# A change to a kernel

A Trainium2 kernel in raw Bass. Each change is traced through the code before it is run; then its result is given, and at the end why.

## The inputs

From the reference program:

~~~python
kernel_name = 'mk_seq_preln_d1_jaxref_r8_426b5c'
~~~

The reference program's inputs, by name, type and shape:

~~~text
L0_attn_x: float32 [4, 1024, 128]
L0_attn_Wq: float32 [128, 768]
L0_attn_Wk: float32 [128, 768]
L0_attn_Wv: float32 [128, 192]
L0_attn_Wb: float32 [128, 6]
L0_attn_Wa: float32 [128, 6]
L0_attn_A_log: float32 [6]
L0_attn_dt_bias: float32 [6]
L0_attn_conv_q: float32 [768, 4]
L0_attn_conv_k: float32 [768, 4]
L0_attn_conv_v: float32 [192, 4]
L0_attn_Wg: float32 [128, 192]
L0_attn_norm_w: float32 [32]
L0_attn_Wo: float32 [192, 128]
L0_ffn_Wqkv: float32 [6, 128, 3072]
L0_ffn_q_scale: float32 [6, 64]
L0_ffn_k_scale: float32 [6, 64]
L0_ffn_Wo: float32 [6, 1024, 128]
L0_ffn_ln_g: float32 [6, 128]
L0_ffn_ln_b: float32 [6, 128]
L0_ffn_W1: float32 [6, 128, 682]
L0_ffn_b1: float32 [6, 682]
L0_ffn_W2: float32 [6, 341, 128]
L0_ffn_b2: float32 [6, 128]
~~~

## The kernel

This version passes the check below. Parts that the changes do not touch are left out, as marked.

~~~python
from contextlib import ExitStack
import numpy as np
import concourse.bass as bass
from concourse import mybir
ALU = mybir.AluOpType
ACT = mybir.ActivationFunctionType
AX = mybir.AxisListType
F32 = mybir.dt.float32
BF16 = mybir.dt.bfloat16
P = 128
NB = 4
L = 1024
NT = L // P
# ... lines 14 to 23 left out
DEPTH, HEADS, DH, WIN = 6, 16, 64, 32
# ... lines 25 to 34 left out
GELU = "gelu_and_others"
# ... lines 36 to 45 left out
UNITS = 2 * NT * DEPTH
# ... lines 47 to 50 left out
NIT = UNITS * UP
LEAD = 7
# ... lines 53 to 75 left out
        banks = whole.enter_context(nc.psum_tensor("banks", [P, 8, 512], F32))
# ... lines 77 to 92 left out
def delta_layer(nc, sbuf, names, p, y, msk, ident, ones, cst, c, cols, load_done, init_done,
# ... lines 94 to 96 left out
    with ExitStack() as ctx:
# ... lines 98 to 192 left out
        for t in range(-1, NT + 1):
            attend, behind, ahead = 0 <= t < NT, t >= 1, t + 1 < NT
            LAST_LN, NEXT_LN = 1, 1 + behind
            with nc.Block(no_gpsimd_drain=True) as block:
# ... lines 197 to 399 left out
                def _(a):
                    link = linker(a, act_step)
                    def square(n):
                        a.wait_ge(xc_ready, n)
                        a.activation(lsq[:], xc[:], ACT.Square).then_inc(lnsq_ready, 1)
# ... lines 405 to 421 left out
                    a.preload_act_table_set(LN_EXP)
                    if not attend:
                        if ahead:
                            take_x()
                            square(NEXT_LN)
                            rstd(NEXT_LN, p[6])
                        if behind:
                            inverse_o()
                            take_o()
                            square(LAST_LN)
# ... lines 432 to 453 left out
                    for n in range(NCH + PRE):
                        if behind and n == 4:
                            take_o()
                        if behind and n == 10:
                            square(LAST_LN)
# ... lines 459 to 470 left out
                    a.preload_act_table_set(LN_EXP)
# ... lines 472 to 518 left out
                    for pair in range(H1 // 2):
                        more = pair + 1 < H1 // 2
                        for i in range(1, LEVELS):
# ... lines 522 to 527 left out
                            if ahead and not more:
                                if i == 1:
                                    take_x()
                                elif i == 3:
                                    square(NEXT_LN)
# ... lines 533 to 784 left out
def turns(g):
    U = g // 4 + 1
    if U >= UNITS or U < 0 or g + 4 < 0:
# ... lines 788 to 790 left out
def local_layers(nc, sbuf, names, p, banks, y, msk, ident, c, cols, key_mask, rot, weights):
    C_EPS, C_ZERO, C_NORM, C_NSC = cols
    mean_m = msk[:, M_MEAN, :]
    out_bank, turn_bank = p[3], p[2]
    sc = banks[:, 4:6, 0:NB * 2 * WIN]
    sc_in = sc.rearrange("p h (b n) -> p h b n", b=NB)
    pv = banks[:, 6:8, 0:NB * DV1].rearrange("p h (b n) -> p h b n", b=NB)
    with ExitStack() as ctx:
        def sb(name, shape, dt=F32):
            return sbuf(ctx, name, shape, dt)
        w = sb("w2s", [P, WCOLS])
        tabs = sb("tabs", [P, NT, 4, DH])
        kmask = sb("kmask", [P, 2, 2 * WIN], BF16)
        idb = sb("idb", [P, P], BF16)
        kx = sb("kx", [P, NP2, NB, KX])
        qt = sb("qt", [P, NP2, C])
        v_tok = sb("v_tok", [P, 3, 2, HU, DV1])
        v2 = sb("v2", [P, 2, NB, NW, UP * DV1])
        xs = sb("xs", [P, 2, C])
        sq = sb("sq2", [P, 2, C])
        prod = sb("prod", [P, 2, 2, HU, DH])
        turn = sb("turn", [P, ROTS, HU, DH])
        ss = sb("ss", [P, 2, NB, HU])
        lns = sb("lns", [P, NB, HU])
        rs = sb("rs2", [P, 2, NB, HU])
        e = sb("e", [P, 2, NB, 2, 2 * WIN])
        pt = sb("pt", [P, 2, C])
        att = sb("att", [P, 2, NB, 2, DH])
        ot = sb("ot2", [P, 3, C])
        mx = sb("mx", [P, 2, NB])
        rc = sb("rc", [P, 2, NB])
        y1 = sb("y1", [P, NB, 1 + P])
        xf = sb("xf", [P, C])
        xc = sb("xc2", [P, C])
        hid = msk[:, M_OFF:M_OFF + FC * NB, :].rearrange("p (i b) n -> p i (b n)", b=NB)
        w_init, init_ready = names("w_init", "init_ready")
        wq_loaded, wo_loaded, w1_loaded, ws_loaded, tab_loaded = names(
            "wq_loaded", "wo_loaded", "w1_loaded", "ws_loaded", "tab_loaded")
        (tab_ready, xs_ready, a_done, a_free0, a_free1, sq_done, red_done, ln_done, stat_done,
         add_done, rot_done, t_done, t_taken, kept, vd0, vd1, v_moved, scores_ready, max_done,
         sub_done, exp_done, pv_done, rc_done, att_done, o_done, res_done, xf_ready, sq1_ready,
         lnv_done, rstd_ready, xn_ready, carry_done, xm_done) = names(
            "tab2_ready", "xs2_ready", "a_done", "a_free0", "a_free1", "sq2_done", "red_done", "ln2_done",
            "stat_done", "add_done", "rot_done", "t_done", "t_taken", "kept", "vd0", "vd1", "v_moved",
            "scores_ready", "max_done", "sub_done", "exp_done", "pv_done", "rc_done", "att_done",
            "o2_done", "res_done", "xf_ready", "sq1_ready", "lnv_done", "rstd2_ready", "xn2_ready",
            "carry_done", "xm_done")
        a_free, vd = (a_free0, a_free1), (vd0, vd1)
        def vec(i, n=P):
            return w[0:n, W_VEC + i:W_VEC + i + 1]
        a_use, t_use = {}, {}
        for g in range(FIRST, LAST):
            feed, order = g + LEAD < NIT, turns(g)
            for n in range(2):
                if feed:
                    a_use["x", g, n] = len(a_use)
            if feed:
                a_use["x", g, 2] = len(a_use)
            for name in ffn_products(g):
                a_use["c", g // 8 - 1, name] = len(a_use)
            if order:
                t_use[order[0]] = len(t_use)
                t_use[order[1]] = len(t_use)
            if 0 <= g < NIT:
                t_use["p", g] = len(t_use)
            if 0 <= g - 1 < NIT:
                t_use["att", g - 1] = len(t_use)
        def item(g, n):
            U, i = (g + LEAD) // 4, (g + LEAD) % 4
            return (U, 2 * i + n) if n < 2 else (U, 8 + i)
        def item_use(U, i):
# ... lines 862 to 867 stand in the diff
            @block.sync
            def _(sp):
                sp.dma_start(sq[:, 0, 0:4 * WIN], key_mask).then_inc(w_init, 16)
                sp.dma_start(tabs[:], rot).then_inc(w_init, 16)
                sp.dma_start(w[:], weights[0]).then_inc(w_init, 16)
                sp.wait_ge(w_init, 48)
            @block.vector
            def _(v):
                for ap in (y[:, :, 0:1], kx[:], v2[:], y1[:], qt[:]):
                    v.memset(ap, 0.0)
                v.memset(v_tok[:], 1.0)
                v.tensor_copy(idb[:], ident).then_inc(init_ready, 1)
                v.wait_ge(w_init, 48)
                v.tensor_copy(kmask[:].rearrange("p t n -> p (t n)"), sq[:, 0, 0:4 * WIN]).then_inc(init_ready, 1)
                v.tensor_tensor(tabs[:].rearrange("p t i d -> p t (i d)"),
                                tabs[:].rearrange("p t i d -> p t (i d)"),
                                over_batches(w[:, W_S:W_S + 4 * DH], NT), ALU.mult).then_inc(init_ready, 1)
                v.wait_ge(init_ready, 3)
        nc.all_engine_barrier(sems_to_clear=range(w_init.num, init_ready.num + 1))
        def heads_cols(ap, h):
            return ap[:, 0:3 * INNER].rearrange("p (k h n) -> p k h n", k=3, h=2)[:, :, h, :]
        def all_layers():
            with nc.Block(no_gpsimd_drain=True) as block:
                @block.sync
                def _(sp):
                    for U in range(UNITS):
                        h, layer, u = U % 2, U // LU, U % LU
                        if U >= 2:
                            sp.wait_ge(pv_done, 4 * (U - 1))
                            for x in range(2):
                                sp.dma_start(v2[x * 64:x * 64 + WIN, h, :, 0, :],
                                             v2[x * 64 + WIN:(x + 1) * 64, h, :, NW - 1, :]).then_inc(v_moved, 16)
                            sp.wait_ge(v_moved, 32 * (U - 1))
                        for i in range(2):
                            for b in (2 * i, 2 * i + 1):
                                n = item_use(U, 8 + b)
                                sp.wait_ge(a_free[n % 2], n // 2 + 1)
                            slot, to = (2 * U + i) % 3, slice(2 * i, 2 * i + 2)
                            for x in range(2):
                                src = v_tok[:, slot, :, x * UP:(x + 1) * UP, :].rearrange("p b h d -> p b (h d)")
                                sp.dma_start(v2[x * 64 + WIN:(x + 1) * 64, h, to, 0, :], src[0:WIN, :, :])\
                                    .then_inc(vd[h], 16)
                                for m in range(1, NW):
                                    sp.dma_start(v2[x * 64:(x + 1) * 64, h, to, m, :],
                                                 src[(m - 1) * WIN:(m + 1) * WIN, :, :]).then_inc(vd[h], 16)
                        if layer + 1 < DEPTH and u >= LU - 2:
                            sp.wait_ge(a_done, item_use(U, 11) + 1)
                            sp.dma_start(heads_cols(w, h), heads_cols(weights[layer + 1], h)).then_inc(wq_loaded, 16)
                        if layer and u == 0:
                            sp.wait_ge(o_done, NP2 * NT * layer - 4)
                            sp.dma_start(w[:, W_O:W_O + 4 * P], weights[layer, :, W_O:W_O + 4 * P])\
                                .then_inc(wo_loaded, 16)
                        if layer and u == 1:
                            sp.wait_ge(o_done, NP2 * NT * layer)
                            sp.dma_start(w[:, W_O + 4 * P:W_2], weights[layer, :, W_O + 4 * P:W_2])\
                                .then_inc(wo_loaded, 16)
                        if layer and u == 2:
                            n = a_use["c", NT * layer - 1, "down"]
                            sp.wait_ge(a_free[n % 2], n // 2 + 1)
                            sp.dma_start(w[:, W_1:W_O], weights[layer, :, W_1:W_O]).then_inc(w1_loaded, 16)
                            sp.dma_start(w[:, W_2:], weights[layer, :, W_2:]).then_inc(w1_loaded, 16)
                        if layer + 1 < DEPTH and u == 2:
                            if layer:
                                sp.wait_ge(tab_ready, NT * layer)
                            sp.dma_start(w[:, W_S:W_1], weights[layer + 1, :, W_S:W_1]).then_inc(ws_loaded, 16)
                        if U >= 3 and u % 2 and (U - 3) // 2 < TILES - NT:
                            t = (U - 3) // 2
                            sp.wait_ge(red_done, 16 * (t + 1))
                            sp.dma_start(tabs[:, t % NT, :, :], rot[:, t % NT, :, :]).then_inc(tab_loaded, 16)
                    sp.wait_ge(vd0, VDMA * UNITS // 2)
                    sp.wait_ge(vd1, VDMA * UNITS // 2)
                    sp.wait_ge(v_moved, 32 * (UNITS - 2))
                    sp.wait_ge(wq_loaded, 32 * (DEPTH - 1))
                    sp.wait_ge(wo_loaded, 32 * (DEPTH - 1))
                    sp.wait_ge(w1_loaded, 32 * (DEPTH - 1))
                    sp.wait_ge(ws_loaded, 16 * (DEPTH - 1))
                    sp.wait_ge(tab_loaded, 16 * (TILES - NT))
                @block.tensor
                def _(pe):
# ... lines 947 to 952 stand in the diff
                    def project(g, n):
                        U, i = item(g, n)
                        t, h, kind, b = U // 2, U % 2, i // 4, i % 4
                        use = a_use["x", g, n]
                        if i == 0:
                            pe.wait_ge(xs_ready, 2 * t + 2)
                            if U >= LU and U % LU < 2:
                                pe.wait_ge(wq_loaded, 32 * (U // LU - 1) + 16 * (U % LU + 1))
                        bank_free(use)
                        at = (W_K, W_Q, W_V)[kind] + h * 512
                        pe.matmul(a_bank(use), xs[:, t % 2, b * P:(b + 1) * P], w[:, at:at + 512],
                                  start=True, stop=True).then_inc(a_done, 1)
                    def scores(g):
                        U, j, t = g // 4, (g // 4 % 2) * 4 + g % 4, g // 8
                        pe.wait_ge(t_taken, t_use["q", U, 3] + 1)
                        if g:
                            pe.wait_ge(sub_done, g)
                        kind = min(t % NT, 1)
                        for n in range(NW):
                            for h in range(2):
                                r = slice(h * DH, (h + 1) * DH)
                                at = h * DH + min(n, 1) * WIN
                                pe.matmul(blocks(sc[n * WIN:(n + 1) * WIN, h, :]), idb[r, at:at + WIN],
                                          kmask[r, kind:kind + 1, :].to_broadcast([DH, NB, 2 * WIN]),
                                          start=True, stop=False, skip_group_check=True)
                        for b in range(NB):
                            for n in range(NW):
                                for h in range(2):
                                    r = slice(h * DH, (h + 1) * DH)
                                    last = pe.matmul(
                                        sc[n * WIN:(n + 1) * WIN, h, b * 2 * WIN:(b + 1) * 2 * WIN],
                                        qt[r, j, b * P + n * WIN:b * P + (n + 1) * WIN],
                                        kx[r, j, b, n * WIN:(n + 2) * WIN],
                                        start=False, stop=True, skip_group_check=True)
                        last.then_inc(scores_ready, 1)
                    def turn_heads(r):
                        kind, U, b = r
                        seq = U * 8 + (4 if kind == "q" else 0) + b
                        pe.wait_ge(rot_done, seq + 1)
                        turn_free(t_use[r])
                        src = turn[:, seq % ROTS, :, :].rearrange("p h d -> p (h d)")
                        for i in range(UP):
                            last = pe.transpose(turn_bank[:, i * P:(i + 1) * P], src[:, i * P:(i + 1) * P], ident)
                        last.then_inc(t_done, 1)
                    def turn_probs(g):
                        pe.wait_ge(exp_done, g + 1)
                        turn_free(t_use["p", g])
                        for b in range(NB):
                            last = pe.transpose(turn_bank[:, b * P:(b + 1) * P],
                                                e[:, g % 2, b, :, :].rearrange("p h n -> p (h n)"), ident)
                        last.then_inc(t_done, 1)
                    def values(g):
                        U, i = g // 4, g % 4
                        h2, t = U % 2, U // 2
                        pe.wait_ge(t_taken, t_use["p", g] + 1)
                        if i == 0:
                            pe.wait_ge(vd[h2], VDMA * (t + 1))
                            if t:
                                pe.wait_ge(v_moved, 32 * (U - 1))
                        if g:
                            pe.wait_ge(att_done, g)
                        for b in range(NB):
                            for n in range(NW):
                                for h in range(2):
                                    r = slice(h * DH, (h + 1) * DH)
                                    last = pe.matmul(
                                        pv[n * WIN:(n + 1) * WIN, h, b, :],
# ... lines 1020 to 1025 left out
                        turn_free(t_use["att", g])
                        for b in range(NB):
                            last = pe.transpose(turn_bank[:, b * P:(b + 1) * P],
                                                att[:, g % 2, b, :, :].rearrange("p h n -> p (h n)"), ident)
                        last.then_inc(t_done, 1)
                    def output(g):
                        j = g % NP2
                        pe.wait_ge(t_taken, t_use["att", g] + 1)
                        layer, i = g // (NP2 * NT), g % (NP2 * NT)
                        if layer and i in (0, 4):
                            pe.wait_ge(wo_loaded, 32 * (layer - 1) + 16 * (i // 4 + 1))
                        if j == 0 and g:
                            pe.wait_ge(res_done, g // 8)
                        pe.matmul(out_bank, w[:, W_O + j * P:W_O + (j + 1) * P], ot[:, g % 3, :],
                                  start=(j == 0), stop=(j == NP2 - 1)).then_inc(o_done, 1)
                    def ffn(t, name):
                        n = a_use["c", t, name]
                        bank_free(n)
                        if name == "mean":
                            pe.wait_ge(xf_ready, 2 * t + 2)
                            pe.matmul(a_bank(n), mean_m, xf[:], start=True, stop=True).then_inc(a_done, 1)
                        elif name == "var":
                            pe.wait_ge(sq1_ready, t + 1)
                            pe.matmul(a_bank(n), mean_m, hid[:, 0, :], start=True, stop=True).then_inc(a_done, 1)
                        elif name == "down":
                            for i in range(FC):
                                m = a_use["c", t, ("lin", i)]
                                pe.wait_ge(a_free[m % 2], m // 2 + 1)
                                r = FROWS[i]
                                last = pe.matmul(a_bank(n), w[0:r, W_2 + i * P:W_2 + (i + 1) * P], hid[0:r, i, :],
                                                 start=(i == 0), stop=(i == FC - 1))
                            last.then_inc(a_done, 1)
                        else:
                            which, i = name
                            pe.wait_ge(xn_ready, t + 1)
                            if t >= NT and t % NT == 0:
                                pe.wait_ge(w1_loaded, 32 * (t // NT))
                            r = FROWS[i]
                            at = W_1 + i * P + (FF if which == "gate" else 0)
                            pe.matmul(a_bank(n)[0:r, :], w[:, at:at + r], xf[:], start=True, stop=True)\
                                .then_inc(a_done, 1)
                    for g in range(FIRST, LAST):
                        feed, attend, behind = g + LEAD < NIT, 0 <= g < NIT, 0 <= g - 1 < NIT
                        order = turns(g)
                        if attend:
                            scores(g)
                        if 0 <= g - 2 < NIT:
                            output(g - 2)
                        if order:
                            turn_heads(order[0])
                        if feed:
                            project(g, 0)
                        if order:
                            turn_heads(order[1])
                        if feed:
                            project(g, 1)
                        if behind:
                            values(g - 1)
                        if attend:
                            turn_probs(g)
                        if feed:
                            project(g, 2)
                        if behind:
                            turn_att(g - 1)
                        for name in ffn_products(g):
                            ffn(g // 8 - 1, name)
                @block.scalar
                def _(a):
                    def square(g, n):
                        U, i = item(g, n)
                        use = a_use["x", g, n]
                        a.wait_ge(a_done, use + 1)
                        if i < 8:
                            r = U * 8 + i
                            if r >= 2:
                                a.wait_ge(red_done, r - 1)
                            a.activation(sq[:, r % 2, :], a_bank(use), ACT.Square).then_inc(sq_done, 1)
                        else:
                            b = i - 8
                            W = U - 2 if b < 2 else U - 1
                            if W >= 0:
                                a.wait_ge(vd[W % 2], VDMA * (W // 2 + 1))
                            a.activation(v_tok[:, (2 * U + b // 2) % 3, b % 2, :, 0:DH],
                                         a_bank(use).rearrange("p (h d) -> p h d", h=HU), ACT.Copy)\
                                .then_inc(a_free[use % 2], 1)
                    def inverse_norms(q):
                        a.wait_ge(red_done, 4 * q + 4)
                        a.activation(lns[:], ss[:, q % 2, :, :], ACT.Ln, scale=2.0 ** LN_SHIFT,
                                     bias=c(C_NORM)).then_inc(ln_done, 1)
                        a.wait_ge(ln_done, q + 1)
                        if q >= 2:
                            a.wait_ge(rot_done, 4 * q - 4)
                        a.activation(rs[:, q % 2, :, :], lns[:], ACT.Exp, scale=-0.5, bias=c(C_NSC))\
                            .then_inc(stat_done, 1)
                    def take_heads(r):
                        kind, U, b = r
                        h = U % 2
                        a.wait_ge(t_done, t_use[r] + 1)
                        if U >= 2:
                            a.wait_ge(scores_ready, 4 * (U - 1))
                        src = turn_bank.rearrange("p (i n) -> p i n", i=UP)
                        if kind == "k":
                            if U >= 2:
                                a.wait_ge(kept, U - 1)
                            a.activation(kx[:, h * UP:(h + 1) * UP, b, WIN:KX], src, ACT.Copy).then_inc(t_taken, 1)
                        else:
                            a.activation(qt[:, h * UP:(h + 1) * UP, b * P:(b + 1) * P], src, ACT.Copy)\
                                .then_inc(t_taken, 1)
                    def take_probs(g):
                        a.wait_ge(t_done, t_use["p", g] + 1)
                        if g >= 2:
                            a.wait_ge(pv_done, g - 1)
                        a.activation(pt[:, g % 2, :], turn_bank, ACT.Copy).then_inc(t_taken, 1)
                    def take_att(g):
                        a.wait_ge(t_done, t_use["att", g] + 1)
                        if g >= 3:
                            a.wait_ge(o_done, g - 2)
                        a.activation(ot[:, g % 3, :], turn_bank, ACT.Copy).then_inc(t_taken, 1)
                    def exponents(g):
                        a.wait_ge(sub_done, g + 1)
                        a.activation(e[:, g % 2, :, :, :], e[:, g % 2, :, :, :], ACT.Exp, scale=QK_SCALE)\
                            .then_inc(exp_done, 1)
                    def ffn(t, k):
                        if k == 2:
                            n = a_use["c", t, "mean"]
                            a.wait_ge(a_free[n % 2], n // 2 + 1)
                            if t:
                                n = a_use["c", t - 1, "down"]
                                a.wait_ge(a_done, n + 1)
                            a.activation(hid[:, 0, :], xc[:], ACT.Square).then_inc(sq1_ready, 1)
                        elif k == 3:
                            n = a_use["c", t, "var"]
                            a.wait_ge(a_done, n + 1)
                            a.activation(hid[:, 1, :], a_bank(n), ACT.Ln, bias=c(C_EPS))\
                                .then_inc(a_free[n % 2], 1)
                            a.wait_ge(a_free[n % 2], n // 2 + 1)
                            a.activation(hid[:, 2, :], hid[:, 1, :], ACT.Exp, scale=-0.5).then_inc(rstd_ready, 1)
                        elif k == 5:
                            if t >= NT and t % NT == 0:
                                a.wait_ge(w1_loaded, 32 * (t // NT))
                            a.wait_ge(xn_ready, t + 1)
                            for i in range(FC):
                                n = a_use["c", t, ("gate", i)]
                                a.wait_ge(a_done, n + 1)
                                a.activation(hid[0:FROWS[i], i, :], a_bank(n)[0:FROWS[i], :], ACT.Gelu,
                                             bias=vec(V_GATE + i, FROWS[i])).then_inc(a_free[n % 2], 1)
                            a.preload_act_table_set(LN_EXP)
                    a.preload_act_table_set(LN_EXP)
                    for g in range(FIRST, LAST):
                        feed, attend, behind = g + LEAD < NIT, 0 <= g < NIT, 0 <= g - 1 < NIT
                        order, U = turns(g), (g + LEAD) // 4
                        if order:
                            take_heads(order[0])
                        if attend:
                            exponents(g)
                        if feed:
                            square(g, 0)
                        if order:
                            take_heads(order[1])
                        if feed:
                            square(g, 1)
                        if 8 <= g and g % 8 == 5:
                            a.preload_act_table_set(GELU)
                        if attend:
                            take_probs(g)
                        if feed:
                            square(g, 2)
                        if behind:
                            take_att(g - 1)
                        if feed and (g + LEAD) % 2:
                            inverse_norms(2 * U + (g + LEAD) % 4 // 2)
                        if 8 <= g:
                            ffn(g // 8 - 1, g % 8)
                @block.gpsimd
                def _(gp):
                    def swapped_sum(U, i):
                        r = U * 8 + i
                        use = item_use(U, i)
                        gp.wait_ge(a_free[use % 2], use // 2 + 1)
                        if r >= ROTS:
                            m = r - ROTS
                            gp.wait_ge(t_done, t_use["kq"[m // 4 % 2], m // 8, m % 4] + 1)
                        halves = "p h (s d) -> p h s d"
                        gp.tensor_tensor(turn[:, r % ROTS, :, :].rearrange(halves, s=2),
                                         prod[:, r % 2, 0, :, :].rearrange(halves, s=2),
                                         prod[:, r % 2, 1, :, :].rearrange(halves, s=2)[:, :, ::-1, :],
                                         ALU.add).then_inc(add_done, 1)
                    def normalise(U, i):
                        r, q, b = U * 8 + i, U * 2 + i // 4, i % 4
                        gp.wait_ge(stat_done, q + 1)
                        gp.wait_ge(add_done, r + 1)
                        gp.tensor_tensor(turn[:, r % ROTS, :, :], turn[:, r % ROTS, :, :],
                                         along(rs[:, q % 2, b, :], DH), ALU.mult).then_inc(rot_done, 1)
                    for i in range(4):
                        swapped_sum(0, i)
                    for half in range(2 * UNITS):
                        U, i = half // 2, half % 2 * 4
                        N, m = (half + 1) // 2, (half + 1) % 2 * 4
                        more = half + 1 < 2 * UNITS
                        normalise(U, i)
                        normalise(U, i + 1)
                        if more:
                            swapped_sum(N, m)
                        normalise(U, i + 2)
                        normalise(U, i + 3)
                        if more:
                            for n in range(1, 4):
                                swapped_sum(N, m + n)
                @block.vector
                def _(v):
                    def rotate(g, n):
                        U, i = item(g, n)
                        use = a_use["x", g, n]
# ... lines 1239 to 1245 stand in the diff
                        v.tensor_tensor(prod[:, r % 2, :, :, :],
                                        a_bank(use).rearrange("p (h d) -> p h d", h=HU).unsqueeze(1)
                                        .to_broadcast([P, 2, HU, DH]),
                                        tabs[:, t % NT, which, :].unsqueeze(2).to_broadcast([P, 2, HU, DH]),
                                        ALU.mult).then_inc(a_free[use % 2], 1)
                    def sums(g, n):
                        U, i = item(g, n)
# ... lines 1253 to 1258 stand in the diff
                        h = U % 2
                        v.wait_ge(scores_ready, 4 * (U - 1))
                        front = kx[:, h * UP:(h + 1) * UP, :, 0:WIN]
                        if U % LU < 2:
                            v.memset(front, 0.0).then_inc(kept, 1)
                        else:
                            v.tensor_copy(front, kx[:, h * UP:(h + 1) * UP, :, P:KX]).then_inc(kept, 1)
                    def shifted_in(t):
                        half, at = P // 2, t % NT * P
                        if t >= NT:
                            n = a_use["c", t - NT, "down"]
                            v.wait_ge(a_free[n % 2], n // 2 + 1)
                        if t >= 2:
                            v.wait_ge(a_done, item_use(2 * t - 3, 11) + 1)
                        v.tensor_copy(blocks(xs[0:half, t % 2, :]), y[0:half, :, at + 1:at + 1 + P])\
                            .then_inc(xs_ready, 1)
                        v.tensor_copy(blocks(xs[half:P, t % 2, :]), y[half:P, :, at:at + P]).then_inc(xs_ready, 1)
                    def shifted_scores(g):
                        v.wait_ge(scores_ready, g + 1)
                        v.tensor_reduce(mx[:], sc_in, AX.X, ALU.max).then_inc(max_done, 1)
                        v.wait_ge(max_done, g + 1)
                        if g >= 2:
                            v.wait_ge(t_done, t_use["p", g - 2] + 1)
                        v.tensor_tensor(e[:, g % 2, :, :, :].rearrange("p b h n -> p h b n"), sc_in,
                                        mx[:].unsqueeze(3).to_broadcast([P, 2, NB, 2 * WIN]), ALU.subtract)\
                            .then_inc(sub_done, 1)
                    def normalise(g):
                        v.wait_ge(pv_done, g + 1)
                        v.reciprocal(rc[:].unsqueeze(3), pv[:, :, :, DH:DH + 1]).then_inc(rc_done, 1)
                        v.wait_ge(rc_done, g + 1)
                        if g >= 2:
                            v.wait_ge(t_done, t_use["att", g - 2] + 1)
                        v.tensor_tensor(att[:, g % 2, :, :, :].rearrange("p b h n -> p h b n"), pv[:, :, :, 0:DH],
                                        rc[:].unsqueeze(3).to_broadcast([P, 2, NB, DH]), ALU.mult)\
                            .then_inc(att_done, 1)
                    def scale_table(t):
                        v.wait_ge(ws_loaded, 16 * (t // NT + 1))
                        v.wait_ge(tab_loaded, 16 * (t + 1))
                        tile = tabs[:, t % NT, :, :].rearrange("p i d -> p (i d)")
                        v.tensor_tensor(tile, tile, w[:, W_S:W_1], ALU.mult).then_inc(tab_ready, 1)
                    def carry(t):
                        if t % NT:
                            v.tensor_copy(y1[:, :, 0:1], y1[:, :, P:P + 1]).then_inc(carry_done, 1)
                        else:
                            v.memset(y1[:, :, 0:1], 0.0).then_inc(carry_done, 1)
                    def ffn(t, k):
                        at = t % NT * P + 1
                        if k == 0:
                            carry(t)
                            v.wait_ge(o_done, 8 * t + 8)
                            v.wait_ge(carry_done, t + 1)
                            v.tensor_tensor(y1[:, :, 1:1 + P], blocks(out_bank), y[:, :, at:at + P],
                                            ALU.add).then_inc(res_done, 1)
                        elif k == 1:
                            v.wait_ge(res_done, t + 1)
                            half = P // 2
                            v.tensor_copy(blocks(xf[0:half, :]), y1[0:half, :, 1:1 + P]).then_inc(xf_ready, 1)
                            v.tensor_copy(blocks(xf[half:P, :]), y1[half:P, :, 0:P]).then_inc(xf_ready, 1)
                        elif k == 2:
                            n = a_use["c", t, "mean"]
                            v.wait_ge(a_done, n + 1)
                            v.wait_ge(xf_ready, 2 * t + 2)
                            v.tensor_tensor(xc[:], xf[:], a_bank(n), ALU.subtract).then_inc(a_free[n % 2], 1)
                        elif k == 4:
                            v.wait_ge(rstd_ready, t + 1)
                            v.tensor_tensor(xc[:], xc[:], hid[:, 2, :], ALU.mult).then_inc(xm_done, 1)
                            v.wait_ge(xm_done, t + 1)
                            if t >= NT and t % NT == 0:
                                v.wait_ge(w1_loaded, 32 * (t // NT))
                            v.tensor_scalar(xf[:], xc[:], vec(V_G), vec(V_B), ALU.mult, ALU.add)\
                                .then_inc(xn_ready, 1)
                        elif k == 6:
                            for i in range(FC):
                                n, r = a_use["c", t, ("lin", i)], FROWS[i]
                                m = a_use["c", t, ("gate", i)]
                                v.wait_ge(a_done, n + 1)
                                v.wait_ge(a_free[m % 2], m // 2 + 1)
                                v.scalar_tensor_tensor(hid[0:r, i, :], a_bank(n)[0:r, :], vec(V_A + i, r),
                                                       hid[0:r, i, :], ALU.add, ALU.mult)\
                                    .then_inc(a_free[n % 2], 1)
                        elif k == 7:
                            n = a_use["c", t, "down"]
                            v.wait_ge(a_done, n + 1)
                            v.scalar_tensor_tensor(y[:, :, at:at + P], blocks(a_bank(n)), vec(V_B2),
                                                   y1[:, :, 1:1 + P], ALU.add, ALU.add).then_inc(a_free[n % 2], 1)
                    shifted_in(0)
                    for g in range(FIRST, LAST):
                        feed, attend, U = g + LEAD < NIT, 0 <= g < NIT, g // 4 + 1
                        if g % 4 == 0 and 2 <= U < UNITS:
                            keep_keys(U)
                        if attend:
# ... lines 1350 to 1360 stand in the diff
                        if 8 <= g and g % 8 in (1, 2, 4, 6, 7):
                            ffn(g // 8 - 1, g % 8)
                        if g % 8 == 5 and g // 8 + 2 < TILES:
                            shifted_in(g // 8 + 2)
                        if g % 8 == 3 and 0 <= g // 8 - 1 < TILES - NT:
                            scale_table(g // 8 - 1)
            nc.all_engine_barrier(sems_to_clear=range(wq_loaded.num, xm_done.num + 1))
        all_layers()
def final_sum(nc, sbuf, names, p, y, ident, x1_dram, out):
    with ExitStack() as ctx:
        x1 = sbuf(ctx, "x1f", [P, NT, NB, P])
        s = sbuf(ctx, "sf", [P, 4, NB, P])
        o = sbuf(ctx, "of", [P, NT, NB, P])
        x1_loaded = names(*[f"x1_loaded{t}" for t in range(NT)])
        sum_ready, sum_turned, out_ready, out_stored = names(
            "sum_ready", "sum_turned", "out_ready", "out_stored")
        with nc.Block(no_gpsimd_drain=True) as block:
            @block.sync
            def _(sp):
                for t in range(NT):
                    sp.dma_start(x1[:, t, :, :], x1_dram[:, :, t * P:(t + 1) * P]).then_inc(x1_loaded[t], 16)
                for t in range(NT):
                    sp.wait_ge(out_ready, t + 1)
                    sp.dma_start(out[:, t * P:(t + 1) * P, :].rearrange("b p d -> p b d"), o[:, t, :, :])\
                        .then_inc(out_stored, 16)
                sp.wait_ge(out_stored, 16 * NT)
            @block.vector
            def _(v):
                for t in range(NT):
                    v.wait_ge(x1_loaded[t], 16)
                    if t >= 4:
                        v.wait_ge(sum_turned, t - 3)
                    v.tensor_tensor(s[:, t % 4, :, :], x1[:, t, :, :], y[:, :, t * P + 1:(t + 1) * P + 1],
                                    ALU.add).then_inc(sum_ready, 1)
            @block.tensor
            def _(pe):
                for t in range(NT):
                    pe.wait_ge(sum_ready, t + 1)
                    for b in range(NB):
                        last = pe.transpose(p[t][:, b * P:(b + 1) * P], s[:, t % 4, b, :], ident)
                    last.then_inc(sum_turned, 1)
            @block.scalar
            def _(a):
                for t in range(NT):
                    a.wait_ge(sum_turned, t + 1)
                    a.activation(o[:, t, :, :], blocks(p[t]), ACT.Copy).then_inc(out_ready, 1)
def shape_constants():
    i, j = np.arange(P)[:, None], np.arange(P)[None, :]
    m = np.zeros((P, NM, P), np.float32)
    m[:, M_ID], m[:, M_LE], m[:, M_GT] = i == j, i <= j, i > j
    m[:, M_MEAN], m[:, M_ONES], m[:, M_HEADS] = 1.0 / P, 1.0, i // DH == j // DH
    for n in range(LEVELS):
        s = 1 << n
        low = (i // (2 * s) == j // (2 * s)) & (i // s % 2 == 1) & (j // s % 2 == 0)
        m[:, M_OFF + n], m[:, M_OFF + LEVELS + n] = low, low.T
    key = np.zeros((P, 2, 2 * WIN), np.float32)
    r, k = (np.arange(P) % WIN)[:, None], np.arange(2 * WIN)[None, :]
    hidden = np.where(k < WIN, k < r, k - WIN > r)
    key[:] = np.where(hidden, MASKED, 0.0)[:, None, :]
    key[np.arange(P) % DH < WIN, 0, 0:WIN] = MASKED
    half = np.arange(0, DH, 2, dtype=np.float32)
    inv_freq = (1.0 / 10000.0 ** (half / np.float32(DH))).astype(np.float32)
    pos = np.arange(L, dtype=np.float32)
    f = (pos[:, None] * inv_freq[None, :]).astype(np.float32).astype(np.float64)
    base = ((half + np.float32(0.4 * DH)) / np.float32(1.4 * DH)).astype(np.float64)
    scale = base[None, :] ** ((pos - L // 2) / (WIN // 2))[:, None].astype(np.float64)
    full = np.tile(scale, (1, 2))
    cos, sin = np.tile(np.cos(f), (1, 2)), np.tile(np.sin(f), (1, 2))
# ... lines 1429 to 1474 left out
~~~

## The check

Each version is built for the chip and then run in the instruction-level simulator with its race detector on. The run must end, and the outputs must be finite and agree with the reference within bounds. A version can fail by a data race, a semaphore race, a deadlock, NaN or inf, wrong values, a read of memory that it has not written, or a refusal by the build. The simulator fills memory that was never written with NaN and refuses most reads of bytes that still belong to an earlier tile.

## Change 1, to the kernel above

~~~diff
--- before.py
+++ after.py
@@ -862,6 +862,7 @@
             if i < 8:
                 return a_use["x", 4 * U - LEAD + i // 2, i % 2]
             return a_use["x", 4 * U - LEAD + i - 8, 2]
+        sq_use = {item_use(U, i): U * 8 + i for U in range(UNITS) for i in range(8)}
         def a_bank(n):
             return p[n % 2]
         with nc.Block() as block:
@@ -947,6 +948,8 @@
                     def bank_free(n):
                         if n >= 2:
                             pe.wait_ge(a_free[n % 2], n // 2)
+                            if n - 2 in sq_use:
+                                pe.wait_ge(sq_done, sq_use[n - 2] + 1)
                     def turn_free(n):
                         if n:
                             pe.wait_ge(t_taken, n)
@@ -1239,7 +1242,7 @@
                         r, t, kind = U * 8 + i, U // 2, i // 4
                         if i == 0 and t >= NT:
                             v.wait_ge(tab_ready, t - NT + 1)
-                        v.wait_ge(sq_done, r + 1)
+                        v.wait_ge(a_done, use + 1)
                         if r >= 2:
                             v.wait_ge(add_done, r - 1)
                         which = slice(2, 4) if kind == 0 else slice(0, 2)
@@ -1253,6 +1256,7 @@
                         r, q, b = U * 8 + i, U * 2 + i // 4, i % 4
                         if q >= 2:
                             v.wait_ge(stat_done, q - 1)
+                        v.wait_ge(sq_done, r + 1)
                         v.tensor_reduce(ss[:, q % 2, b, :], sq[:, r % 2, :].rearrange("p (h d) -> p h d", h=HU),
                                         AX.X, ALU.add).then_inc(red_done, 1)
                     def keep_keys(U):
@@ -1350,11 +1354,11 @@
                             shifted_scores(g)
                         if feed:
                             rotate(g, 0)
-                            sums(g, 0)
+                            rotate(g, 1)
                         if 0 <= g - 1 < NIT:
                             normalise(g - 1)
                         if feed:
-                            rotate(g, 1)
+                            sums(g, 0)
                             sums(g, 1)
                         if 8 <= g and g % 8 == 1:
                             ffn(g // 8 - 1, 0)
~~~

### Trace

1. The hunks, in order.
- Hunk 1: new dict `sq_use`, mapping the use number of each q/k projection (`item_use(U, i)`, i < 8) to r = 8U + i.
- Hunk 2: `bank_free(n)` on TensorE gains `pe.wait_ge(sq_done, sq_use[n - 2] + 1)`; touches banks `p[0]`, `p[1]` through `a_bank`.
- Hunk 3: `rotate` on VectorE waits on `a_done >= use + 1` instead of `sq_done >= r + 1`; it reads `a_bank(use)`, writes `prod`, increments `a_free`.
- Hunk 4: `sums` gains `v.wait_ge(sq_done, r + 1)` before reading `sq[:, r % 2, :]`.
- Hunk 5: VectorE order becomes rotate 0, rotate 1, normalise, sums 0, sums 1.

2. Hunk 1, are the keys valid? `item_use(U, i)` for i < 8 reads `a_use["x", 4U - LEAD + i // 2, i % 2]`. For U = 0 this is g = -7..-4; for U = 95, i = 7 it is g = 376. `FIRST`, `LAST` and `UP` are left out. `item(g, n)` divides by 4, so with UP = 4, NIT = 384 and feed needs 376 + 7 < 384, which holds. The GpSimd loop calls `item_use(U, i)` through `swapped_sum` for every U and i < 8, so each key exists. No build error arises here.

3. Hunk 2, numbering. With the first fed trip g = -7: uses 0, 1 are items (0,0), (0,1), use 2 is item (0,8). So `sq_use[0] = 0`, `sq_use[1] = 1`, `sq_use[3] = 2`. `sq_done` is incremented only in the `i < 8` branch of `square`, in order of r, so `sq_done >= r + 1` means square r has completed. Use 2 overwrites `p[0]`: it waits `a_free0 >= 1` (rotate 0 done) and `sq_done >= 1` (square 0 done). Both readers finish before the bank is rewritten. Last trip g = 376: r = 766, 767; the wait value is at most 768, the total count of squares. The write-after-read on the bank is closed by the new line.

4. Hunk 3, what went with the removed wait? Before, `rotate` waited for `sq_done >= r + 1`, which gave both "matmul complete" (square waits `a_done >= use + 1`) and "ScalarE has left the bank". Now the two readers are:
- ScalarE: `a.wait_ge(a_done, use + 1)`, for r >= 2 `a.wait_ge(red_done, r - 1)`, then `a.activation(sq[:, r % 2, :], a_bank(use), ACT.Square)`.
- VectorE: `v.wait_ge(a_done, use + 1)`, for r >= 2 `v.wait_ge(add_done, r - 1)`, then `v.tensor_tensor(prod[...], a_bank(use)...)`.

Is either ordered after the other? For g = -7, n = 0, r = 0, use 0: both wait only on `a_done >= 1`. Neither `red_done` nor `add_done` is waited on for r < 2, and `t >= NT` is false, so `tab_ready` is skipped. Both read the bank that `pe.matmul(a_bank(use), ..., w[:, at:at + 512])` filled, on all 128 partitions. The `sq_done` wait now sits in `sums`, after the rotate. Middle trip g = 1, r = 16: square waits `red_done >= 15` (sums 14), rotate waits `add_done >= 15` (swapped_sum 14); neither depends on the other engine's access for r = 16. The Trainium skill, page "PSUM — Partial Sum Buffer", states that two engines on the same bank and quadrant at once raise `PSUM_COLLISION`, a ScalarE read against a VectorE read included, and that colliding readers get wrong data. The two reads of `p[0]` for use 0 are unordered: a PSUM bank conflict, repeated at every r.

5. Hunk 4, the `sq` buffer. `sums` r reads `sq[:, r % 2, :]` after `sq_done >= r + 1`, so the read follows the write. Square r + 2 overwrites that slot after `red_done >= r + 1`. The `ss` slot keeps its `stat_done >= q - 1` wait. This part is sound.

6. Hunk 5, deadlock? Trip g = -7: rotate 0 needs `a_done >= 1`, rotate 1 needs `a_done >= 2`; uses 0 and 1 skip `bank_free`. Sums 0, 1 need squares 0, 1, which need the same `a_done`. General trip: `project(g, 1)` needs `a_free` of use n - 2, freed in an earlier trip by ScalarE's copy or an ffn step, and `turn_heads(order[1])` before it needs `take_heads(order[0])`, which precedes `square(g, 0)`. `normalise(g - 1)` now precedes `sums(g, 0)`; it needs `values(g - 1)`, which depends on `take_probs(g - 1)` and `att_done >= g - 1` from the previous trip. `square(g, 1)` needs `red_done >= r - 1`, met by `sums(g - 1, 1)`. Rotate r needs swapped_sum r - 2, which GpSimd may issue behind two `normalise` calls waiting on `stat_done` of the previous half; those depend on sums of earlier trips. No cycle appears. The body of `turns` is left out.

7. Neighbours on VectorE: rotate 0 and rotate 1 write different `prod` slots (r % 2) and read different banks, each with one PSUM input. They increment `a_free0` and `a_free1` separately, and each later increment of a bank's semaphore follows a matmul that waited on the earlier one, so the counts stay unambiguous.

8. Weighing. Steps 2, 3, 5, 6 and 7 close. Step 4 leaves ScalarE's square and VectorE's rotate reading one PSUM bank with no semaphore between them, from the first projection on. The forecast is a bank conflict on `p[0]` at use 0, reported as a data race before any wrong value could reach the output.

Verdict before the run: it fails with a data race (chance of passing: 10 in 100).

### Result

The version failed with a data race.

~~~text
PsumBankConflict: PSUM bank conflict (core 0): Activation READ(banks) and the earlier DVE READ(banks) both use PSUM bank 0, partitions 0-31, and nothing orders them: the earlier instruction is DVE instruction #2503 and engine Activation is only synchronized with DVE instructions through #2502.
Prior Instruction I-79335 : DVE TensorTensor wait:S[a_done]>=1 out=[dt.float32@prod_set:[[2048, 128], [1, 1024]]] in=[dt.float32@banks_set:[[4096, 128], [0, 2], [1, 512]], dt.float32@tabs_set+128:[[2048, 128], [64, 2], [0, 8], [1, 64]]] op=AluOpType.mult  update:S[a_free0]++1
Current Instruction I-63820 : ACT Activation wait:S[a_done]>=1 out=[dt.float32@sq2_set:[[1024, 128], [1, 512]]] in=[dt.float32@banks_set:[[4096, 128], [1, 512]], 0, 1, 0] func=ActivationFunctionType.Square  update:S[sq2_done]++1
~~~

## Trying a fix

Step 4 found this. DVE #2503 is the rotate of use 0, waiting `a_done >= 1` and raising `a_free0`; the Activation is its square, raising `sq2_done`. Both read bank 0. The square must wait for the rotate's `a_free` count, which keeps the rotate free of `sq_done`.

~~~diff
--- before.py
+++ after.py
@@ -1103,4 +1103,5 @@
                             if r >= 2:
                                 a.wait_ge(red_done, r - 1)
+                            a.wait_ge(a_free[use % 2], use // 2 + 1)
                             a.activation(sq[:, r % 2, :], a_bank(use), ACT.Square).then_inc(sq_done, 1)
                         else:
~~~

Rotate `use` raises `a_free[use % 2]` to `use // 2 + 1`, so the square reads the bank after it. Use + 2 cannot raise that count early, since `bank_free` waits on `sq_done`. The new risk is a deadlock: the square now needs the same trip's rotate, which needs `swapped_sum` r - 2 and scores, and none seems to need this square. The left-out `turns` body and `ROTS` leave a small doubt. Chance of passing: 90 in 100.

The patched version passed the check.

The run confirms that the added wait removes the bank conflict and that no deadlock follows in the simulator; the patched version was not run on a chip. It is a cure: the square truly follows the rotate. All lines of the change stay, and what is given up includes the overlap of the two reads of one bank, which was the fault. The forecast's doubt over the left-out body of `turns` and `ROTS` did not come true.

## Why change 1 failed

The rule comes from the Trainium skill, page "PSUM — Partial Sum Buffer": two engines may not touch one bank and quadrant at once, a read against a read included. Before the change, `v.wait_ge(sq_done, r + 1)` in `rotate` kept VectorE off the bank until the square had completed. A run on a chip is exposed to the same fault: the skill reports `PSUM_COLLISION`, status 1004 and mostly wrong data when such reads overlap.

The trace in hindsight. Step 4 decided it and holds. Steps 2 and 3 rested on left-out lines: `FIRST`, `LAST`, `UP` and `ffn_products`, with UP = 4 and g = -7 inferred from `item`. Step 6 rested on the left-out lines of `turns` and of `turn_att`. The failing run stopped at the conflict, so it did not test step 6's finding of no cycle. The patched version keeps the VectorE order of the change and the ScalarE order of calls, adds one wait to them, and ran to its end. That bears the finding out for these orders.

To carry over. When a wait on another engine's completion is replaced by a wait on the matmul alone, list every engine that reads that PSUM bank and check that one reader still waits for the other; two reads of one bank and quadrant by ScalarE and VectorE need an order too.
